# A change to a kernel

A Trainium2 kernel in raw Bass. Each change is traced through the code before it is run; then its result is given, and at the end why.

## The inputs

From the reference program:

~~~python
kernel_name = 'mk_early_fusion_d1_tok_img256_r4_fdeaf4'
~~~

The reference program's inputs, by name, type and shape:

~~~text
x: float32 [8, 64, 128, 64]
txt: float32 [8, 32, 64]
L0_tok_W: float32 [64, 1152]
L0_attn_w_qkv: float32 [192, 64]
L0_attn_w_proj: float32 [64, 64]
L0_attn_b_proj: float32 [64]
L0_ffn_gate_w: float32 [64, 8]
L0_ffn_gate_b: float32 [8]
L0_ffn_W1: float32 [8, 64, 128]
L0_ffn_b1: float32 [8, 128]
L0_ffn_W2: float32 [8, 128, 64]
L0_ffn_b2: float32 [8, 64]
~~~

## The kernel

This version passes the check below. Parts that the changes do not touch are left out, as marked.

~~~python
from contextlib import ExitStack
import concourse.bass as bass
# ... lines 3 to 8 stand in the diff
P = 128
B, C, T, V = 8, 64, 128, 64
TXT = 32
D = 64
# ... lines 13 to 15 left out
IMG = V * NPATCH
L = IMG + TXT
H, DH = 4, 16
E, HID = 8, 128
PAIRS = B // 2
CH = L // 3
NCH = 3
QTP = IMG // P + 1
LP = QTP * P
KT = IMG // P
HALF = IMG // 2
SCALE = float(DH) ** -0.5
EPS = 1e-5
ROWS = 6 * DH
UNITS = NCH * (1 + KT * H)
# ... lines 31 to 34 left out
C_ID, C_CENTRE, C_MEAN, C_DEN, C_FOLD, C_DFT, C_ORDER, C_TAIL = 0, 128, 256, 384, 512, 576, 592, 600
C_COLS = 632
# ... lines 37 to 44 stand in the diff
PV_LAG = 2 * H
# ... lines 46 to 53 stand in the diff
            return ctx.enter_context(nc.sbuf_tensor(name, shape, dt))
        def bank(name):
            return ctx.enter_context(nc.psum_tensor(name, [P, 512], F32))
        def sem(name):
            return ctx.enter_context(nc.semaphore(name))
        cw_dram = nc.dram_tensor("gates_by_expert", [E, B * L], F32, kind="Internal").ap()
        cst = sb("cst", [P, C_COLS])
        ident = cst[:, C_ID:C_ID + P]
        centre = cst[:, C_CENTRE:C_CENTRE + P]
        mean = cst[:, C_MEAN:C_MEAN + P]
# ... lines 64 to 82 left out
        banks = [bank(f"bank{i}") for i in range(8)]
# ... lines 84 to 89 left out
        preset = sem("preset")
        setup_psum = sem("setup_psum")
        setup_done = sem("setup_done")
# ... lines 93 to 101 stand in the diff
        part2_done = sem("part2_done")
        part3_done = sem("part3_done")
        w_split = sem("w_split")
# ... lines 105 to 121 left out
        def sb1(name, shape, dt=F32):
            return phase1.enter_context(nc.sbuf_tensor(name, shape, dt))
        xt = [sb1(f"x{i}", [P, NPATCH + 1, 4, V]) for i in range(2)]
        text_in = sb1("text_in", [TXT, 2, D])
        h_new = sb1("h_new", [P, L])
# ... lines 127 to 135 stand in the diff
        qs = [sb1(f"q_stack{i}", [P, H, LP], BF16) for i in range(2)]
        ks = [sb1(f"k_stack{i}", [P, H, LP], BF16) for i in range(2)]
        v_tiles = [sb1(f"v_tiles{i}", [P, KT, H, 32]) for i in range(2)]
# ... lines 139 to 151 left out
        recip = sb1("recip", [P, L])
# ... lines 153 to 162 left out
        def side_steps(u, stages, b, par, q, g):
            ahead = q + 1 if par else q + 2
            order = []
            if u == 0:
                for i in range(2):
                    if "finish" in stages:
                        order.append(("spread", i, b - 1, 1 - par, q, g))
                    if "values" in stages:
# ... lines 171 to 178 stand in the diff
                                             ("finish", AT_FINISH, b - 1, 1 - par, q),
                                             ("tokenise", AT_TOKENISE, None, None, q + 2),
                                             ("shift", [AT_SHIFT], b + 1, 1 - par, q + 1),
# ... lines 182 to 197 left out
        def run_phase1(eng, attend_unit, side, after_slot):
            def slot(b, par, q, g, stages):
                for u in range(UNITS):
                    attend_unit(b, par, u, g)
                    for step in side_steps(u, stages, b, par, q, g):
                        side(*step)
                after_slot(b, par)
            for i in range(USES["tokenise"]):
# ... lines 206 to 212 stand in the diff
                side("stack", i, 0, 0, 0, 0)
            for i in range(USES["values"]):
                side("values", i, 0, 0, 0, g_values0)
# ... lines 216 to 235 left out
        def at_least(eng, s, value):
            if not isinstance(value, int) or value > 0:
                eng.wait_ge(s, value)
        def full(eng, i, g):
            eng.wait_ge(side_full, g + i + 1)
            return side_bank
# ... lines 242 to 261 stand in the diff
                def load_x(pair):
                    for bp in range(2):
                        src = x[bass.ds(2 * pair + bp, 1)].rearrange("o c t v -> (o c) t v")
                        for th in range(2):
# ... lines 266 to 269 left out
                            sp.dma_start(xt[bp][part, NPATCH, :, :],
                                         src[:, T - 1:T, :].broadcast_to([C, 4, V])).then_inc(x_loaded, 16)
# ... lines 272 to 304 left out
                def side(stage, i, t, par, pair, g):
                    if (stage, i) == ("spread", 0):
                        sp.wait_ge(o_free, NCH * (t + 1))
                        sp.dma_start(den[:, :], ot[par][DH:P:32, :]).then_inc(den_moved, 16)
                    elif stage == "spread":
                        sp.wait_ge(recip_done, t + 1)
                        sp.dma_start(recip_rows[DH:P:32, :], den[:, :]).then_inc(recip_moved, 16)
                    elif (stage, i) == ("stack", 0):
                        attended, split = UNITS * (t - 1), NCH * (t + 1)
                        at_least(sp, scores_ready, attended)
                        sp.wait_ge(part1_done, split)
                        sp.wait_ge(part2_done, split)
                        sp.wait_ge(part3_done, split)
                        stack_parts(par, range(3))
                    elif stage == "stack":
                        stack_parts(par, range(3, 6))
                    elif stage == "shift":
                        sp.wait_ge(shift_step, 3 * (t + 1))
                        for n in range(3):
# ... lines 324 to 330 stand in the diff
                        load_x(1)
                    elif stage == "tokenise" and isinstance(pair, int) and pair == 0 and i == 3:
                        freed(sp, 2, g)
                        sp.dma_start(h_res[:, :], h_new[:, :]).then_inc(h_copied, 16)
                    elif stage == "finish" and i == 5 and par == 1:
                        freed(sp, 5, g)
                        sp.dma_start(h2_all[:, bass.ds(pair, 1), :].rearrange("p o l -> p (o l)"), h_res[:, :])\
# ... lines 338 to 356 stand in the diff
                                                ALU.subtract).then_inc(part3_done, 1)
                    elif stage == "finish" and i % 2 == 0:
                        freed(pool, i, g)
                        c = i // 2
                        nc.gpsimd.tensor_tensor(on[:, chunk[c]], ot[par][:, chunk[c]], recip[:, chunk[c]], ALU.mult)\
                          .then_inc(on_ready, 1)
                run_phase1(nc.gpsimd, lambda b, par, u, g: None, side, lambda b, par: None)
            @block.scalar
            def _(act):
                act.wait_ge(setup_psum, 1)
                nc.scalar.activation(qkT[:, :], banks[0][:, 0:P], ACT.Copy)
                act.wait_ge(preset, 2)
                for i in range(2):
                    rows = slice(D * i, D * i + D)
                    nc.scalar.activation(vT[rows, i, :], banks[0][rows, P:P + D], ACT.Copy)
                nc.scalar.activation(biases[:, :], banks[0][:, 2 * P:2 * P + E + E // 2], ACT.Copy)
                nc.scalar.activation(projT[:, :], banks[0][:, P + D:P + 2 * D], ACT.Copy).then_inc(setup_done, 1)
                def evacuate_o(b, par, qc):
                    act.wait_ge(o_ready, NCH * b + qc + 1)
                    nc.scalar.activation(ot[par][:, chunk[qc]], o_bank[:, 0:CH], ACT.Copy).then_inc(o_free, 1)
# ... lines 377 to 390 left out
                def side(stage, i, t, par, pair, g):
                    if stage == "project":
                        bank = full(act, i, g)
                        at_least(act, stacked, 16 * 12 * t)
                        nc.scalar.activation(qk_part[0][:, chunk[i]], bank[:, 0:CH], ACT.Copy).then_inc(part1_done, 1)
                    elif stage == "values":
                        bank = full(act, i, g)
                        if i == 0:
                            nc.scalar.activation(v_tiles[par][:, :, :, 0:DH].rearrange("p k h d -> p (k h) d"),
                                                 bank[:, :].rearrange("p (k d) -> p k d", d=DH), ACT.Copy)\
                              .then_inc(side_free, 1)
                        else:
                            for h in range(H):
                                rows = slice(32 * h, 32 * h + 32)
                                last = nc.scalar.activation(v_tail[par][rows, 32 * h:32 * h + DH], bank[rows, 0:DH], ACT.Copy)
                            last.then_inc(side_free, 1)
                    elif stage == "tokenise" and i in (0, 2):
                        bank = full(act, i, g)
                        at_least(act, h_copied, 16 * pair)
                        cols, n = (slice(0, HALF), HALF) if i == 0 else (slice(IMG, L), TXT)
                        nc.scalar.activation(h_new[:, cols], bank[:, 0:n], ACT.Copy).then_inc(side_free, 1)
                    elif stage == "tokenise" and 3 <= i < 6:
                        c = i - 3
                        bank = full(act, i, g)
                        nc.scalar.activation(xc[:, chunk[c]], bank[:, 0:CH], ACT.Copy)
                        nc.scalar.activation(sq[:, chunk[c]], bank[:, 0:CH], ACT.Square).then_inc(side_free, 1)
# ... lines 417 to 437 stand in the diff
                        nc.vector.memset(v_tail[i][32 * h:32 * h + 32, 32 * h + DH:32 * h + DH + 1], 1.0)\
                          .then_inc(preset, 1)
                dve.wait_ge(setup_psum, 2)
                nc.vector.tensor_copy(tok_m[:, :, :].rearrange("p k d -> p d k"),
                                      banks[1][:, :].rearrange("p (d k) -> p d k", k=8)).then_inc(setup_done, 1)
                def side(stage, i, t, par, pair, g):
# ... lines 444 to 452 stand in the diff
                        src = max_bank[i % 3]
                        if i < 2 * QT:
# ... lines 455 to 465 left out
                        if i == MAXU - 1:
# ... lines 467 to 470 left out
                            for h in range(H):
                                rows, col = slice(32 * h, 32 * h + 32), QTP * h + KT
# ... lines 473 to 475 left out
                    elif stage == "shift":
# ... lines 477 to 481 left out
                        nc.vector.tensor_tensor(m_rest[:, :], src, m_part[:, 0, :], ALU.subtract)\
                          .then_inc(side_free, 1)
# ... lines 484 to 488 left out
                    elif stage == "project":
                        dve.wait_ge(part1_done, NCH * t + i + 1)
                        at_least(dve, part3_done, NCH * t)
                        at_least(dve, stacked, 16 * 12 * t)
                        nc.vector.tensor_tensor(qk_rest[:, chunk[i]], side_bank[:, 0:CH], qk_part[0][:, chunk[i]],
                                                ALU.subtract).then_inc(side_free, 1)
                        freed(dve, i, g)
                        nc.vector.tensor_copy(qk_part[1][:, chunk[i]], qk_rest[:, chunk[i]]).then_inc(part2_done, 1)
                    elif stage == "tokenise" and i == 1:
# ... lines 498 to 507 stand in the diff
                            bank = full(dve, i, g)
                            rows = slice(D * par, D * par + D)
                            dve.wait_ge(h_copied, 16 * (pair + 1))
                            dve.wait_ge(ffn_loaded, 16 * N_FFN)
                            nc.vector.scalar_tensor_tensor(out=h_res[rows, chunk[c]], in0=bank[rows, 0:CH],
                                                           scalar=proj_bias[rows, :], in1=h_res[rows, chunk[c]],
                                                           op0=ALU.add, op1=ALU.add).then_inc(side_free, 1)
                def attend_unit(b, par, u, g):
                    if not (isinstance(b, int) and b == B - 1 and u == UNITS // 2):
                        return
# ... lines 518 to 524 stand in the diff
                    dve.wait_ge(w_split, 2)
                    v.tensor_copy(w10[:, :, :], rest).then_inc(w_split, 1)
# ... lines 527 to 535 left out
            def _(pe):
# ... lines 537 to 541 left out
                nc.tensor.transpose(banks[0][:, 2 * P:2 * P + E + E // 2], bias_in[:, :],
                                    ident[0:E + E // 2, 0:E + E // 2]).then_inc(setup_psum, 1)
# ... lines 544 to 593 left out
                def side(stage, i, t, par, pair, g):
                    rows = None if par is None else slice(D * par, D * par + D)
                    if stage == "maxima":
# ... lines 597 to 601 left out
                        if i < 2 * QT:
                            h, qt = divmod(i // 2, KT)
                            last = nc.tensor.matmul(bank[:, :], qs[par][0:ROWS, h, P * qt:P * qt + P],
                                                    ks[par][0:ROWS, h, HALF * (i % 2):HALF * (i % 2) + HALF],
                                                    start=True, stop=True)
                        elif i < 2 * QT + 2:
                            for j in range(16):
                                h, qt = divmod(16 * (i - 2 * QT) + j, KT)
                                last = nc.tensor.matmul(bank[:, TXT * j:TXT * j + TXT], qs[par][0:ROWS, h, P * qt:P * qt + P],
                                                        ks[par][0:ROWS, h, IMG:L], start=True, stop=True)
                        else:
                            c = i - 2 * QT - 2
                            for h in range(H):
                                last = nc.tensor.matmul(bank[32 * h:32 * h + 32, 0:CH], qs[par][0:ROWS, h, IMG:L],
                                                        ks[par][0:ROWS, h, chunk[c]], start=True, stop=True)
                        last.then_inc(max_scores, 1)
                        return
                    if stage == "embed":
                        half, part = i
                        if part == 0:
                            if half == 0:
                                pe.wait_ge(x_loaded, 16 * X_DMAS * (pair + 1))
# ... lines 624 to 630 stand in the diff
                    if stage == "shift":
                        pe.wait_ge(neg_max, t + 1)
                        nc.tensor.matmul(bank[:, 0:P], negm[:, 0, :], ident, start=True, stop=False,
                                         skip_group_check=True)
# ... lines 635 to 642 stand in the diff
                            for tile in range(KT):
                                last = nc.tensor.matmul(bank[:, D * tile:D * tile + D], xn[:, P * tile:P * tile + P],
                                                        vT[:, par, :], start=True, stop=True)
                        else:
                            for h in range(H):
                                last = nc.tensor.matmul(bank[32 * h:32 * h + 32, 0:DH], xn[:, IMG:L],
                                                        vT[:, par, DH * h:DH * h + DH], start=True, stop=True)
                    elif stage == "tokenise":
                        if i < 2:
                            last = embed(i, 3)
                        elif i == 2:
                            last = nc.tensor.matmul(bank[:, 0:TXT], text_in[:, :, :].rearrange("t b d -> t (b d)"),
# ... lines 655 to 663 stand in the diff
                            pe.wait_ge(recip_moved, 16 * (t + 1))
                        if i % 2 == 0:
                            last = nc.tensor.matmul(bank[:, 0:CH], den_sel, recip_rows[:, chunk[c]], start=True, stop=True)
                        else:
                            pe.wait_ge(on_ready, NCH * t + c + 1)
                            last = nc.tensor.matmul(bank[rows, 0:CH], projT[:, :], on[:, chunk[c]], start=True, stop=True)
                    last.then_inc(side_full, 1)
# ... lines 671 to 680 left out
        total = sb("total", [P, TILES, 1])
        cw_t = sb("cw_t", [P, P])
# ... lines 683 to 690 stand in the diff
        h2 = [sb(f"h2_{i}", [D, L]) for i in range(2)]
        hid = sb("hid", [P, 4, CH])
        prod = sb("prod", [P, 4, CH])
        acc = sb("acc", [P, 2, L])
        outs = [sb(f"outs{i}", [P, KT, D]) for i in range(2)]
# ... lines 696 to 704 stand in the diff
        gate_step = sem("gate_step")
        gate_exp = sem("gate_exp")
# ... lines 707 to 716 left out
        out_stored = sem("out_stored")
        zeroed = sem("zeroed")
# ... lines 719 to 735 stand in the diff
                for m in range(2 * YPB):
                    bp, place = divmod(m, YPB)
                    c, k = divmod(place, 4)
                    if not step_first:
                        product(2 * n + bp, bp, c, k, n)
                    for name, i in [] if ends else AT_NORM.get(m, []):
                        norm_step(name, i, n + 1)
# ... lines 743 to 749 stand in the diff
                for name, i in AT_NORM[m]:
                    norm_step(name, i, 0)
            pair(0)
            with eng.Fori(1, PAIRS - 1) as n:
# ... lines 754 to 760 stand in the diff
            return ap.broadcast_to([P, TILES, E])
        with nc.Block() as block:
            @block.sync
            def _(sp):
                def stack(p):
                    sp.wait_ge(x_split, 3 * p + 3)
                    for bp in range(2):
                        rows = slice(D * bp, D * bp + D)
# ... lines 769 to 771 left out
                def store_gates(p):
                    sp.wait_ge(norm_read, NORM_FILLS * (p + 1))
                    for bp in range(2):
                        first = L * (2 * p + bp)
                        sp.dma_start(cw_dram[:, first:first + IMG].rearrange("e (t j) -> t e j", t=KT),
                                     cw_t[D * bp:D * bp + D, :]).then_inc(cw_stored, 16)
# ... lines 778 to 814 left out
            def _(pool):
                def product(b, bp, c, k, n):
# ... lines 817 to 826 left out
                    if k == 3:
                        if c == 0:
                            pool.wait_ge(h2_loaded[bp], 16 * (n + 1))
# ... lines 830 to 844 stand in the diff
                    for e in (2 * k, 2 * k + 1):
                        act.wait_ge(hid_full, KPB * b + E * c + e + 1)
# ... lines 847 to 849 left out
                def norm_step(name, i, p):
                    if name == "centre":
                        if i == 0:
                            at_least(act, x_split, 3 * p)
                        act.wait_ge(norm_full, NORM_FILLS * p + i + 1)
# ... lines 855 to 868 stand in the diff
                        act.wait_ge(gate_step, CHOICE * p + 2)
                        nc.scalar.activation(gate_e[:, :, :], gate_e[:, :, :], ACT.Exp).then_inc(gate_exp, 1)
                def evacuate_out(b, bp, fills):
                    act.wait_ge(out_full, b + 1)
                    nc.scalar.activation(outs[bp][:, :, :].rearrange("p t c -> p (t c)"), banks[6][:, :], ACT.Copy)
                    nc.scalar.activation(out_tail[bp][:, :], banks[7][0:TXT, 0:D], ACT.Copy).then_inc(out_read, 1)
                run_phase2(nc.scalar, product, norm_step, evacuate_out)
                evacuate_out(B - 1, 1, 0)
            @block.vector
            def _(dve):
# ... lines 879 to 885 stand in the diff
                def product(b, bp, c, k, n):
                    if (c, k) == (0, 0):
# ... lines 888 to 890 left out
                    v.scalar_tensor_tensor(out=prod[:, k, :], in0=banks[4 + k % 2][:, 0:CH], scalar=b2_sb[:, k:k + 1],
                                           in1=cwb[bp][:, k, chunk[c]], op0=ALU.add, op1=ALU.mult).then_inc(y_read, 1)
                lg = logits[:, :, :]
                CHOOSE = [
# ... lines 895 to 909 left out
                    lambda: v.reciprocal(total[:, :, :], total[:, :, :]),
                    lambda: v.tensor_tensor(hit[:, :, :], hit[:, :, :], gate_e[:, :, :], ALU.mult),
# ... lines 912 to 931 stand in the diff
                        for bp in range(2):
                            v.tensor_tensor(logits[:, KT * bp:KT * bp + KT, :],
                                            bank[:, 0:P].rearrange("p (t b e) -> p b t e", b=2, e=E)[:, bp],
                                            gate_bias[:, :].unsqueeze(1).broadcast_to([P, KT, E]), ALU.add)
                        v.tensor_tensor(logits[0:TXT, 2 * KT:TILES, :],
                                        bank[0:TXT, P:P + 2 * E].rearrange("p (b e) -> p b e", e=E),
                                        gate_bias[0:TXT, :].unsqueeze(1).broadcast_to([TXT, 2, E]), ALU.add)\
                          .then_inc(norm_read, 1)
                    elif name == "choose":
                        if i == 0:
                            dve.wait_ge(norm_read, NORM_FILLS * p + GATES + 1)
# ... lines 943 to 948 left out
                    elif name == "split":
# ... lines 950 to 952 left out
                        elif i == 1:
                            dve.wait_ge(x_split, 3 * p + 1)
                            ins = v.tensor_copy(x_part[1][:, :], x_rest[:, :])
                        else:
                            dve.wait_ge(x_split, 3 * p + 2)
                            ins = v.tensor_tensor(x_part[2][:, :], x_rest[:, :], x_part[1][:, :], ALU.subtract)
                        ins.then_inc(x_split, 1)
# ... lines 960 to 967 stand in the diff
                def experts_out(b, bp, c, k):
                    pe.wait_ge(gelu_done, KPB * b + E * c + 2 * k + 2)
                    at_least(pe, y_read, YPB * b + 4 * c + k - 1)
                    for o in range(2):
                        e = 2 * k + o
                        last = nc.tensor.matmul(banks[4 + k % 2][D * o:D * o + D, 0:CH], w2_sb[:, e, :],
                                                hid[:, e % 4, :], start=True, stop=True)
                    last.then_inc(y_full, 1)
                def product(b, bp, c, k, n):
# ... lines 977 to 980 left out
                    for e in (2 * k, 2 * k + 1):
                        at_least(pe, gelu_done, KPB * b + E * c + e - 3)
                        for i, (w, xs) in enumerate(((w01, x01), (w10, x01), (w20, x02))):
                            last = nc.tensor.matmul(banks[e % 4][:, 0:CH], w[:, e, :],
                                                    xs[:, bass.ds(b, 1), chunk[c]].rearrange("p o l -> p (o l)"),
                                                    start=(i == 0), stop=(i == 2))
                        last.then_inc(hid_full, 1)
# ... lines 988 to 990 left out
                        experts_out(b, bp, c - 1, 3)
# ... lines 992 to 1016 stand in the diff
                        last = nc.tensor.matmul(bank[0:TXT, P:P + 2 * E], y2[:, IMG:L],
                                                gate_pair[:, :, :].rearrange("p b e -> p (b e)"), start=True, stop=True)
                    else:
                        pe.wait_ge(gate_step, CHOICE * (p + 1))
                        nc.tensor.transpose(bank[:, 0:P], hit[:, 0:2 * KT, :].rearrange("p t e -> p (t e)"), ident)
                        last = nc.tensor.transpose(bank[0:2 * E, P:P + TXT],
                                                   hit[0:TXT, 2 * KT:TILES, :].rearrange("p t e -> p (t e)"),
                                                   ident[0:TXT, 0:TXT])
                    last.then_inc(norm_full, 1)
                def fold_batch(b, bp, fills):
                    pe.wait_ge(norm_read, fills)
                    at_least(pe, out_read, b)
                    pe.wait_ge(summed, YPB * (b + 1))
                    for t in range(KT):
                        nc.tensor.matmul(banks[6][:, D * t:D * t + D], acc[:, bp, P * t:P * t + P], fold,
# ... lines 1032 to 1038 stand in the diff
def constants():
    import numpy as np
# ... lines 1041 to 1068 left out
~~~

## The check

Each version is built for the chip and then run in the instruction-level simulator with its race detector on. The run must end, and the outputs must be finite and agree with the reference within bounds. A version can fail by a data race, a semaphore race, a deadlock, NaN or inf, wrong values, a read of memory that it has not written, or a refusal by the build. The simulator fills memory that was never written with NaN and refuses most reads of bytes that still belong to an earlier tile.

## Change 1, to the kernel above

~~~diff
--- before.py
+++ after.py
@@ -3,6 +3,7 @@
 from concourse import mybir
 F32 = mybir.dt.float32
 BF16 = mybir.dt.bfloat16
+I32 = mybir.dt.int32
 ALU = mybir.AluOpType
 ACT = mybir.ActivationFunctionType
 AX = mybir.AxisListType
@@ -37,8 +38,7 @@
 AT_VALUES = [0, 3]
 AT_RECIP = 5
 AT_FINISH = [14, 17, 20, 23, 26, 29]
-AT_TOKENISE = [42, 47, 50, 53, 56, 59, 62, 65, 68]
-AT_REFINE = 80
+AT_TOKENISE = [42, 47, 50, 53, 56, 59, 62, 66, 69, 72]
 FIRST_MAX = 14
 AT_SHIFT = FIRST_MAX + 71
 AT_PROJECT = [90, 93, 96]
@@ -46,8 +46,8 @@
 N_SETUP = 11
 SHIFT_DMAS = 3
 N_FFN = 8
-PRESETS = 20
-USES = {"tokenise": 9, "project": 3, "values": 2, "shift": 1, "finish": 6}
+PRESETS = 21
+USES = {"tokenise": 10, "project": 3, "values": 2, "shift": 1, "finish": 6}
 def build(nc, x, txt, tok_w, w_qkv, w_proj, b_proj, gate_w, gate_b, w1, b1, w2, b2, consts, out):
     with ExitStack() as ctx:
         def sb(name, shape, dt=F32):
@@ -93,9 +93,8 @@
         x_loaded = sem("x_loaded")
         side_full = sem("side_full")
         side_free = sem("side_free")
-        rstd_act = sem("rstd_act")
-        rstd_dve = sem("rstd_dve")
-        xn_ready = sem("xn_ready")
+        roots_step = sem("roots_step")
+        roots2_step = sem("roots2_step")
         h_copied = sem("h_copied")
         h_stored = sem("h_stored")
         part1_done = sem("part1_done")
@@ -127,9 +126,8 @@
         h_res = sb1("h_res", [P, L])
         xc = sb1("xc", [P, L])
         sq = sb1("sq", [P, L])
-        var = sb1("var", [P, L])
-        rstd = sb1("rstd", [P, L])
-        rstd_sq = sb1("rstd_sq", [P, L])
+        roots = sb1("roots", [P, 2 * KT + 2])
+        root_work = sb1("root_work", [P, 2, 2 * KT + 2])
         xn = sb1("xn", [P, L])
         qk_part = [sb1(f"qk_part{i}", [P, L], BF16) for i in range(3)]
         qk_rest = sb1("qk_rest", [P, L])
@@ -171,8 +169,6 @@
                         order.append(("stack", i, b + 1, 1 - par, q + 1, g))
             if u == AT_RECIP and "finish" in stages:
                 order.append(("recip", 0, b - 1, 1 - par, q, g))
-            if u == AT_REFINE and "tokenise" in stages:
-                order.append(("refine", 0, None, None, q + 2, g))
             if u == 0 and "load" in stages:
                 order.append(("load", 0, None, None, q + 2, g))
             for stage, at, t, tpar, pair in (("values", AT_VALUES, b + 1, 1 - par, q + 1),
@@ -206,7 +202,6 @@
                 for j in range(3 if i < 2 else 0):
                     side("embed", (i, j), None, None, 0, 0)
                 side("tokenise", i, None, None, 0, 0)
-            side("refine", 0, None, None, 0, 0)
             for i in range(USES["project"]):
                 side("project", i, 0, 0, 0, USES["tokenise"])
             for i in range(2):
@@ -242,20 +237,49 @@
         def freed(eng, i, g):
             at_least(eng, side_free, g + i + 1)
         X_DMAS = 9
+        ROOT_STEPS = 12
         chunk = [slice(c * CH, (c + 1) * CH) for c in range(NCH)]
-        def guess_rstd(act, var, rstd, rstd_sq, n, done):
-            nc.scalar.activation(rstd_sq[:, :], var[:, :], ACT.Ln).then_inc(done, 1)
-            act.wait_ge(done, 3 * n + 1)
-            nc.scalar.activation(rstd[:, :], rstd_sq[:, :], ACT.Exp, scale=-0.5).then_inc(done, 1)
-            act.wait_ge(done, 3 * n + 2)
-            nc.scalar.activation(rstd_sq[:, :], rstd[:, :], ACT.Square).then_inc(done, 1)
-        def refine_rstd(dve, var, rstd, rstd_sq, c, n, guessed, done):
-            dve.wait_ge(guessed, 3 * n + 3)
-            nc.vector.scalar_tensor_tensor(out=rstd_sq[:, chunk[c]], in0=var[:, chunk[c]], scalar=-0.5,
-                                           in1=rstd_sq[:, chunk[c]], op0=ALU.mult, op1=ALU.mult).then_inc(done, 1)
-            dve.wait_ge(done, 2 * (NCH * n + c) + 1)
-            nc.vector.scalar_tensor_tensor(out=rstd[:, chunk[c]], in0=rstd_sq[:, chunk[c]], scalar=1.5,
-                                           in1=rstd[:, chunk[c]], op0=ALU.add, op1=ALU.mult).then_inc(done, 1)
+        NORM_TILES = [slice(P * t, min(P * t + P, L)) for t in range(KT + 1)]
+        WIDE = 3 * P
+        wide = [slice(WIDE * i, min(WIDE * i + WIDE, L)) for i in range(NCH)]
+        def token_variances(bank, squares):
+            for t, tokens in enumerate(NORM_TILES):
+                rows = slice(0, tokens.stop - tokens.start)
+                last = nc.tensor.matmul(bank[rows, 2 * t:2 * t + 2], squares[:, tokens], mean[:, 0:P:D],
+                                        start=True, stop=True)
+            return last
+        def inverse_roots(dve, y, work, bank, done, n):
+            v, t = work[:, 0, :], work[:, 1, :]
+            base = ROOT_STEPS * n
+            full, tail = slice(0, 2 * KT), slice(2 * KT, 2 * KT + 2)
+            nc.vector.tensor_scalar(v[:, full], bank[:, full], EPS, None, ALU.add).then_inc(done, 1)
+            nc.vector.tensor_scalar(v[0:TXT, tail], bank[0:TXT, tail], EPS, None, ALU.add).then_inc(done, 1)
+            dve.wait_ge(done, base + 2)
+            nc.vector.tensor_scalar(t.bitcast(I32), v.bitcast(I32), 1, None, ALU.arith_shift_right).then_inc(done, 1)
+            dve.wait_ge(done, base + 3)
+            nc.vector.tensor_scalar(y.bitcast(I32), t.bitcast(I32), -1, 0x5F3759DF, ALU.mult, ALU.add).then_inc(done, 1)
+            step = base + 4
+            for newton in range(3):
+                dve.wait_ge(done, step)
+                nc.vector.tensor_tensor(t, y, y, ALU.mult).then_inc(done, 1)
+                dve.wait_ge(done, step + 1)
+                nc.vector.scalar_tensor_tensor(out=t, in0=v, scalar=-0.5, in1=t, op0=ALU.mult, op1=ALU.mult)\
+                  .then_inc(done, 1)
+                dve.wait_ge(done, step + 2)
+                last = nc.vector.scalar_tensor_tensor(out=y, in0=t, scalar=1.5, in1=y, op0=ALU.add, op1=ALU.mult)
+                if newton < 2:
+                    last.then_inc(done, 1)
+                step += 3
+            return last
+        def spread_roots(bank, roots, i):
+            for t in range(3 * i, 3 * i + 3):
+                tokens = NORM_TILES[t]
+                n = tokens.stop - tokens.start
+                for bp in range(2):
+                    last = nc.tensor.matmul(bank[D * bp:D * bp + D, tokens.start - WIDE * i:tokens.stop - WIDE * i],
+                                            roots[0:n, 2 * t + bp:2 * t + bp + 1].broadcast_to([n, D]),
+                                            ident[0:n, 0:n], start=True, stop=True)
+            return last
         with nc.Block() as block:
             @block.sync
             def _(sp):
@@ -324,7 +348,7 @@
                             row = slice(ROWS + n, ROWS + n + 1)
                             sp.dma_start(qs[par][row, :, :], m_part[:, n, :]).then_inc(shifted, 16)
                     elif stage == "load":
-                        sp.wait_ge(xn_ready, pair)
+                        sp.wait_ge(side_free, g)
                         load_x(pair)
                     elif stage == "tokenise" and isinstance(pair, int) and pair == 0 and i == 2:
                         sp.wait_ge(side_full, 3)
@@ -338,19 +362,13 @@
                           .then_inc(h_stored, 16)
                         sp.wait_ge(h_stored, 16 * (pair + 1))
                         if not (isinstance(t, int) and t == B - 1):
-                            sp.wait_ge(xn_ready, pair + 2)
                             sp.dma_start(h_res[:, :], h_new[:, :]).then_inc(h_copied, 16)
                 run_phase1(nc.sync, attend_unit, side, lambda b, par: None)
                 sp.wait_ge(ffn_loaded, 16 * N_FFN)
             @block.gpsimd
             def _(pool):
                 def side(stage, i, t, par, pair, g):
-                    if stage == "refine":
-                        for c in range(NCH):
-                            pool.wait_ge(rstd_dve, 2 * (NCH * pair + c + 1))
-                            last = nc.gpsimd.tensor_tensor(xn[:, chunk[c]], xc[:, chunk[c]], rstd[:, chunk[c]], ALU.mult)
-                        last.then_inc(xn_ready, 1)
-                    elif stage == "project":
+                    if stage == "project":
                         pool.wait_ge(part2_done, NCH * t + i + 1)
                         at_least(pool, stacked, 16 * 12 * t)
                         nc.gpsimd.tensor_tensor(qk_part[2][:, chunk[i]], qk_rest[:, chunk[i]], qk_part[1][:, chunk[i]],
@@ -417,21 +435,19 @@
                     elif stage == "finish" and i % 2 == 0:
                         bank = full(act, i, g)
                         nc.scalar.activation(recip[:, chunk[i // 2]], bank[:, 0:CH], ACT.Copy).then_inc(side_free, 1)
-                    elif stage == "tokenise" and i == 8:
-                        freed(act, 8, g)
-                        guess_rstd(act, var, rstd, rstd_sq, pair, rstd_act)
                 run_phase1(nc.scalar, attend_unit, side, lambda b, par: evacuate_o(b, par, NCH - 1))
             @block.vector
             def _(dve):
                 nc.vector.memset(proj_in[:, :, :], 0.0).then_inc(preset, 1)
                 nc.vector.memset(vT[:, :, :], 0.0).then_inc(preset, 1)
+                nc.vector.memset(root_work[:, :, :], 1.0).then_inc(preset, 1)
                 for i in range(2):
                     nc.vector.memset(v_tiles[i][:, :, :, :], 0.0).then_inc(preset, 1)
                     nc.vector.memset(v_tail[i][:, :], 0.0).then_inc(preset, 1)
                     nc.vector.memset(ks[i][ROWS:ROWS + 3, :, :], 1.0).then_inc(preset, 1)
                 nc.vector.memset(negm[:, :, :], 0.0).then_inc(preset, 1)
                 nc.vector.memset(recip_rows[:, :], 0.0).then_inc(preset, 1)
-                dve.wait_ge(preset, 10)
+                dve.wait_ge(preset, 11)
                 for i in range(2):
                     nc.vector.memset(v_tiles[i][:, :, :, DH:DH + 1], 1.0).then_inc(preset, 1)
                     for h in range(H):
@@ -444,9 +460,6 @@
                     if stage == "recip":
                         dve.wait_ge(den_moved, 16 * (t + 1))
                         nc.vector.reciprocal(den[:, :], den[:, :]).then_inc(recip_done, 1)
-                    elif stage == "refine":
-                        for c in range(NCH):
-                            refine_rstd(dve, var, rstd, rstd_sq, c, pair, rstd_act, rstd_dve)
                     elif stage == "maxima":
                         n = MAXU * t + i
                         dve.wait_ge(max_scores, n + 1)
@@ -498,10 +511,12 @@
                         bank = full(dve, i, g)
                         at_least(dve, h_copied, 16 * pair)
                         nc.vector.tensor_copy(h_new[:, HALF:IMG], bank[:, :]).then_inc(side_free, 1)
-                    elif stage == "tokenise" and i >= 6:
-                        c = i - 6
-                        bank = full(dve, i, g)
-                        nc.vector.tensor_scalar(var[:, chunk[c]], bank[:, 0:CH], EPS, None, ALU.add).then_inc(side_free, 1)
+                    elif stage == "tokenise" and i == 6:
+                        inverse_roots(dve, roots[:, :], root_work, full(dve, i, g), roots_step, pair).then_inc(side_free, 1)
+                    elif stage == "tokenise" and i > 6:
+                        bank, tokens = full(dve, i, g), wide[i - 7]
+                        nc.vector.tensor_tensor(xn[:, tokens], xc[:, tokens], bank[:, 0:tokens.stop - tokens.start],
+                                                ALU.mult).then_inc(side_free, 1)
                     elif stage == "finish":
                         c = i // 2
                         if i % 2 == 1:
@@ -518,7 +533,6 @@
                     rest = xc[:, 0:E * HID].rearrange("p (e n) -> p e n", e=E)
                     low, high = slice(0, D), slice(D, P)
                     v = nc.vector
-                    dve.wait_ge(xn_ready, PAIRS)
                     v.tensor_copy(w01[:, :, :], w1_sb[:, :, :]).then_inc(w_split, 1)
                     dve.wait_ge(w_split, 1)
                     v.tensor_tensor(rest, w1_sb[:, :, :], w01[:, :, :], ALU.subtract).then_inc(w_split, 1)
@@ -624,7 +638,7 @@
                             freed(pe, half - 1, g)
                         embed(half, part)
                         return
-                    if stage in ("spread", "stack", "load", "recip", "refine"):
+                    if stage in ("spread", "stack", "load", "recip"):
                         return
                     bank = side_bank
                     freed(pe, i - 1, g)
@@ -635,8 +649,6 @@
                         last = nc.tensor.matmul(bank[:, 0:TXT], negm[:, 1, :], cst[:, C_TAIL:C_TAIL + TXT],
                                                 start=False, stop=True, skip_group_check=True)
                     elif stage == "project":
-                        if i == 0:
-                            pe.wait_ge(xn_ready, pair + 1)
                         last = nc.tensor.matmul(bank[:, 0:CH], qkT[rows, :], xn[rows, chunk[i]], start=True, stop=True)
                     elif stage == "values":
                         if i == 0:
@@ -655,9 +667,10 @@
                                                     ident[0:TXT, 0:TXT], start=True, stop=True)
                         elif i < 6:
                             last = nc.tensor.matmul(bank[:, 0:CH], centre, h_new[:, chunk[i - 3]], start=True, stop=True)
+                        elif i == 6:
+                            last = token_variances(bank, sq)
                         else:
-                            freed(pe, i - 3, g)
-                            last = nc.tensor.matmul(bank[:, 0:CH], mean, sq[:, chunk[i - 6]], start=True, stop=True)
+                            last = spread_roots(bank, roots, i - 7)
                     elif stage == "finish":
                         c = i // 2
                         if i == 0:
@@ -683,8 +696,9 @@
         cw_tail = sb("cw_tail", [2 * E, TXT])
         x01 = sb("x01", [P, B, L], BF16)
         x02 = sb("x02", [P, B, L], BF16)
-        y2, xc2, sq2, var2 = sb("y2", [P, L]), sb("xc2", [P, L]), sb("sq2", [P, L]), sb("var2", [P, L])
-        rstd2, rstd2_sq = sb("rstd2", [P, L]), sb("rstd2_sq", [P, L])
+        y2, xc2, sq2 = sb("y2", [P, L]), sb("xc2", [P, L]), sb("sq2", [P, L])
+        roots2 = sb("roots2", [P, 2 * KT + 2])
+        root_work2 = sb("root_work2", [P, 2, 2 * KT + 2])
         x_part = [sb(f"x_part{i}", [P, L], BF16) for i in range(3)]
         x_rest = sq2
         cwb = [sb(f"cwb{i}", [P, E // 2, L]) for i in range(2)]
@@ -696,9 +710,6 @@
         out_tail = [sb(f"out_tail{i}", [TXT, D]) for i in range(2)]
         norm_full = sem("norm_full")
         norm_read = sem("norm_read")
-        rstd2_act = sem("rstd2_act")
-        rstd2_dve = sem("rstd2_dve")
-        y2_ready = sem("y2_ready")
         x_part0 = sem("x_part0")
         x_split = sem("x_split")
         x_stacked = sem("x_stacked")
@@ -719,17 +730,16 @@
         X_STACKS = 8
         KPB = NCH * E
         YPB = KPB // 2
-        NORM_FILLS = 2 * NCH + 2
-        GATES, TURN = 2 * NCH, 2 * NCH + 1
+        NORM_FILLS = 2 * NCH + 3
+        ROOTS, GATES, TURN = NCH, 2 * NCH + 1, 2 * NCH + 2
         CHOICE = 17
         order = cst[:, C_ORDER:C_ORDER + E]
         AT_NORM = {0: [("centre", 0)], 1: [("centre", 1)], 2: [("centre", 2)],
-                   3: [("mean", 0)], 4: [("mean", 1)], 5: [("mean", 2)], 6: [("ln", 0)], 7: [("exp", 0)],
-                   9: [("refine", 0)], 10: [("refine", 1)], 11: [("refine", 2)], 13: [("gates", 0)],
-                   14: [("choose", 0), ("split", 0)], 15: [("choose", 1), ("split", 1)],
-                   16: [("choose", 2), ("split", 2)], 17: [("choose", 3)], 18: [("choose", 4)], 19: [("choose", 5)],
-                   20: [("turn", 0)]}
-        FOLD_LAST, FOLD_FIRST = 6, 21
+                   3: [("roots", 0)], 5: [("scale", 0)], 6: [("scale", 1)], 7: [("scale", 2)], 9: [("gates", 0)],
+                   10: [("split", 0), ("choose", 0)], 11: [("split", 1), ("choose", 1)],
+                   12: [("split", 2), ("choose", 2)], 13: [("choose", 3)], 14: [("choose", 4)], 15: [("choose", 5)],
+                   16: [("turn", 0)]}
+        FOLD_LAST, FOLD_FIRST = 8, 20
         def run_phase2(eng, product, norm_step, fold_batch, step_first=False):
             def pair(n):
                 ends = isinstance(n, int) and n == PAIRS - 1
@@ -743,7 +753,7 @@
                     if step_first:
                         product(2 * n + bp, bp, c, k, n)
                     if m == FOLD_LAST and not (isinstance(n, int) and n == 0):
-                        fold_batch(2 * n - 1, 1, NORM_FILLS * (n + 1) + (0 if ends else 2 * NCH))
+                        fold_batch(2 * n - 1, 1, NORM_FILLS * (n + 1) + (0 if ends else GATES))
                     if m == FOLD_FIRST:
                         fold_batch(2 * n, 0, NORM_FILLS * (n + 1) + (0 if ends else NORM_FILLS))
             for m in sorted(AT_NORM):
@@ -754,7 +764,7 @@
                 pair(n)
             pair(PAIRS - 1)
         def norm_bank(p, fill):
-            return banks[fill] if isinstance(p, int) and p == 0 else banks[7]
+            return banks[fill % 8] if isinstance(p, int) and p == 0 else banks[7]
         def over_slots(ap):
             return ap.unsqueeze(1).broadcast_to([P, TILES, E])
         def over_experts(ap):
@@ -830,15 +840,7 @@
                         pool.wait_ge(summed, first + 3)
                         nc.gpsimd.tensor_tensor(acc[0:D, bp, chunk[c]], acc[0:D, bp, chunk[c]], h2[bp][:, chunk[c]],
                                                 ALU.add).then_inc(summed, 1)
-                def norm_step(name, i, p):
-                    if name == "refine":
-                        if i == 0:
-                            at_least(pool, x_split, 3 * p)
-                            at_least(pool, norm_full, NORM_FILLS * p)
-                        pool.wait_ge(rstd2_dve, 3 * (NCH * p + i + 1))
-                        nc.gpsimd.tensor_tensor(y2[:, chunk[i]], xc2[:, chunk[i]], rstd2[:, chunk[i]], ALU.mult)\
-                          .then_inc(y2_ready, 1)
-                run_phase2(nc.gpsimd, product, norm_step, lambda b, bp, fills: None, step_first=True)
+                run_phase2(nc.gpsimd, product, lambda name, i, p: None, lambda b, bp, fills: None, step_first=True)
             @block.scalar
             def _(act):
                 def product(b, bp, c, k, n):
@@ -855,14 +857,8 @@
                         src = norm_bank(p, i)[:, 0:CH]
                         nc.scalar.activation(xc2[:, chunk[i]], src, ACT.Copy)
                         nc.scalar.activation(sq2[:, chunk[i]], src, ACT.Square).then_inc(norm_read, 1)
-                    elif name == "ln":
-                        act.wait_ge(norm_read, NORM_FILLS * p + 2 * NCH)
-                        nc.scalar.activation(rstd2_sq[:, :], var2[:, :], ACT.Ln).then_inc(rstd2_act, 1)
-                    elif name == "exp":
-                        act.wait_ge(rstd2_act, 2 * p + 1)
-                        nc.scalar.activation(rstd2[:, :], rstd2_sq[:, :], ACT.Exp, scale=-0.5).then_inc(rstd2_act, 1)
                     elif name == "gates":
-                        act.wait_ge(y2_ready, NCH * p + NCH)
+                        act.wait_ge(norm_read, NORM_FILLS * p + GATES)
                         at_least(act, x_stacked, 16 * X_STACKS * p)
                         nc.scalar.activation(x_part[0][:, :], y2[:, :], ACT.Copy).then_inc(x_part0, 1)
                     elif (name, i) == ("choose", 1):
@@ -879,7 +875,8 @@
                 v = nc.vector
                 v.memset(logits[:, :, :], 0.0).then_inc(zeroed, 1)
                 v.memset(gate_pair[:, :, :], 0.0).then_inc(zeroed, 1)
-                dve.wait_ge(zeroed, 2)
+                v.memset(root_work2[:, :, :], 1.0).then_inc(zeroed, 1)
+                dve.wait_ge(zeroed, 3)
                 for bp in range(2):
                     rows = slice(D * bp, D * bp + D)
                     v.tensor_copy(gate_pair[rows, bp, :], gate_sb[rows, :]).then_inc(zeroed, 1)
@@ -912,20 +909,15 @@
                     lambda: v.tensor_tensor(hit[:, :, :], hit[:, :, :], over_experts(total[:, :, :]), ALU.mult),
                 ]
                 def norm_step(name, i, p):
-                    if name == "mean":
-                        dve.wait_ge(norm_full, NORM_FILLS * p + NCH + i + 1)
-                        v.tensor_scalar(var2[:, chunk[i]], norm_bank(p, NCH + i)[:, 0:CH], EPS, None, ALU.add)\
+                    if name == "roots":
+                        dve.wait_ge(norm_full, NORM_FILLS * p + ROOTS + 1)
+                        inverse_roots(dve, roots2[:, :], root_work2, norm_bank(p, ROOTS), roots2_step, p).then_inc(norm_read, 1)
+                    elif name == "scale":
+                        fill, tokens = ROOTS + 1 + i, wide[i]
+                        dve.wait_ge(norm_full, NORM_FILLS * p + fill + 1)
+                        v.tensor_tensor(y2[:, tokens], xc2[:, tokens],
+                                        norm_bank(p, fill)[:, 0:tokens.stop - tokens.start], ALU.mult)\
                           .then_inc(norm_read, 1)
-                    elif name == "refine":
-                        dve.wait_ge(rstd2_act, 2 * p + 2)
-                        c, done = chunk[i], 3 * (NCH * p + i)
-                        v.tensor_tensor(rstd2_sq[:, c], rstd2[:, c], rstd2[:, c], ALU.mult).then_inc(rstd2_dve, 1)
-                        dve.wait_ge(rstd2_dve, done + 1)
-                        v.scalar_tensor_tensor(out=rstd2_sq[:, c], in0=var2[:, c], scalar=-0.5, in1=rstd2_sq[:, c],
-                                               op0=ALU.mult, op1=ALU.mult).then_inc(rstd2_dve, 1)
-                        dve.wait_ge(rstd2_dve, done + 2)
-                        v.scalar_tensor_tensor(out=rstd2[:, c], in0=rstd2_sq[:, c], scalar=1.5, in1=rstd2[:, c],
-                                               op0=ALU.add, op1=ALU.mult).then_inc(rstd2_dve, 1)
                     elif name == "gates":
                         dve.wait_ge(norm_full, NORM_FILLS * p + GATES + 1)
                         bank = norm_bank(p, GATES)
@@ -960,8 +952,9 @@
                     elif name == "turn":
                         dve.wait_ge(norm_full, NORM_FILLS * p + TURN + 1)
                         at_least(dve, cw_stored, 16 * 3 * p)
-                        v.tensor_copy(cw_t[:, :], banks[7][:, 0:P])
-                        v.tensor_copy(cw_tail[:, :], banks[7][0:2 * E, P:P + TXT]).then_inc(norm_read, 1)
+                        bank = norm_bank(p, TURN)
+                        v.tensor_copy(cw_t[:, :], bank[:, 0:P])
+                        v.tensor_copy(cw_tail[:, :], bank[0:2 * E, P:P + TXT]).then_inc(norm_read, 1)
                 run_phase2(nc.vector, product, norm_step, lambda b, bp, fills: None, step_first=True)
             @block.tensor
             def _(pe):
@@ -992,25 +985,24 @@
                     elif bp > 0 or not (isinstance(n, int) and n == 0):
                         experts_out(b - 1, 1 - bp, NCH - 1, 3)
                 def norm_step(name, i, p):
-                    fill = {"centre": i, "mean": NCH + i, "gates": GATES, "turn": TURN}.get(name)
+                    fill = {"centre": i, "roots": ROOTS, "scale": ROOTS + 1 + i, "gates": GATES, "turn": TURN}.get(name)
                     if fill is None:
                         return
                     bank = norm_bank(p, fill)
-                    if not (isinstance(p, int) and p == 0):
-                        pe.wait_ge(norm_read, NORM_FILLS * p + fill)
-                    elif name == "mean":
-                        pe.wait_ge(norm_read, NCH)
+                    if not (isinstance(p, int) and p == 0 and name in ("centre", "scale") and i > 0):
+                        at_least(pe, norm_read, NORM_FILLS * p + fill)
                     if name == "centre":
                         if i == 0:
                             at_least(pe, out_read, 2 * p - 3)
                         last = nc.tensor.matmul(bank[:, 0:CH], centre,
                                                 h2_all[:, bass.ds(p, 1), chunk[i]].rearrange("p o l -> p (o l)"),
                                                 start=True, stop=True)
-                    elif name == "mean":
-                        last = nc.tensor.matmul(bank[:, 0:CH], mean, sq2[:, chunk[i]], start=True, stop=True)
+                    elif name == "roots":
+                        last = token_variances(bank, sq2)
+                    elif name == "scale":
+                        last = spread_roots(bank, roots2, i)
                     elif name == "gates":
                         at_least(pe, out_read, 2 * p - 2)
-                        pe.wait_ge(y2_ready, NCH * p + NCH)
                         for t in range(KT):
                             nc.tensor.matmul(bank[:, 2 * E * t:2 * E * t + 2 * E], y2[:, P * t:P * t + P],
                                              gate_pair[:, :, :].rearrange("p b e -> p (b e)"), start=True, stop=True)
@@ -1032,7 +1024,7 @@
                                          start=True, stop=True)
                     nc.tensor.matmul(banks[7][0:TXT, 0:D], acc[:, bp, IMG:L], fold, start=True, stop=True)\
                       .then_inc(out_full, 1)
-                pe.wait_ge(zeroed, 4)
+                pe.wait_ge(zeroed, 5)
                 run_phase2(nc.tensor, product, norm_step, fold_batch)
                 experts_out(B - 1, 1, NCH - 1, 3)
                 fold_batch(B - 1, 1, NORM_FILLS * PAIRS)
~~~

### Trace

1. The hunks in order.
- `I32` is added.
- `AT_TOKENISE` gets ten entries and `AT_REFINE` goes. `PRESETS` becomes 21 and `USES["tokenise"]` becomes 10.
- Semaphores `rstd_act`, `rstd_dve`, `xn_ready` are replaced by `roots_step`, `roots2_step`.
- `var`, `rstd`, `rstd_sq` are replaced by `roots` [128, 2*KT+2] and `root_work` [128, 2, 2*KT+2].
- The refine stage goes. Helpers `token_variances`, `inverse_roots`, `spread_roots` are added.
- SP: `load` waits on `side_free`, and the `xn_ready` wait before the `h_res` copy goes.
- Pool and ACT lose their rstd work. DVE gains a memset and tokenise steps 6 to 9. PE gets fills 6 to 9.
- Phase 2: `NORM_FILLS` is 9, ROOTS 3, GATES 7, TURN 8. `AT_NORM`, `FOLD_LAST` and `FOLD_FIRST` move.
- `norm_bank` becomes `banks[fill % 8]`, and turn reads `norm_bank(p, TURN)`. `zeroed` counts 5.

2. Shapes. `h_new[:, HALF:IMG]` takes a whole 512-column bank, so IMG=1024, KT=8, L=1056, CH=352. `NORM_TILES` is eight tiles of 128 and one of 32. `wide` is 0:384, 384:768, 768:1056. Roots have 18 columns. `spread_roots` i=2 covers t=6,7,8 and ends at bank column 288. All fit one bank.

3. Are the small matmuls right? `squares[:, tokens]` against `mean[:, 0:P:D]` picks columns 0 and 64 and gives [n, 2]. The old use put each half's mean on that half's partitions, so these are the two batch means. The spread multiplies a broadcast root column by identity, giving out[m, j] = root[j] on partitions 0:64 or 64:128. Each matmul is a complete group with disjoint live data. The Trainium skill on PSUM says `first_mm` clears bits and not data, so earlier columns survive. Closed.

4. Root arithmetic. `done` counts 2 for v, 1 for the shift, 1 for the guess, then 3+3+2, making 12 = `ROOT_STEPS`. The waits are base+2, +3, then 4,5,6, 7,8,9, 10,11,12. Each read follows its producer. Could the fp32 ALU spoil the integer guess? The VectorE page says int operands are converted and exact only below 2^24. Near 1.6e9 the rounding is about 64 to 128 units, tiny for a guess, and three Newton steps absorb it. The shift stands alone in raw-bit mode. Rows 32:128 of the tail columns hold 1.0 from the memset, so no NaN arises.

5. Presets. The memsets before the wait are proj_in, vT, root_work, six in the loop, negm and recip_rows: 11. The later ones are 2*(1+4)=10, total 21. ACT's `preset >= 2` still means proj_in and vT, since root_work is third.

6. Phase 1 buffers. PE fill 6 waits `side_free >= g+6`, so all three `sq` chunks are written. Fill 7 waits g+7, set by the last Newton step, so `roots` is ready. DVE writes `xn` under fills 7, 8, 9. The prologue project has g=10 and waits `side_free >= 10`, which replaces `xn_ready`. Older PE reads of `xn` precede fill 7 in PE order, and DVE waits for that fill. `xc` is read by DVE before the next pair's fills let ACT overwrite it.

7. Removed waits on SP. The `h_res` copy keeps `freed(sp, 5, g)`, and every earlier fill's release lies below that count, including the `h_new` writes. For `load`, g is the count at the slot's start, covering fills of earlier slots, the embeds' pair among them. The slot table is partly left out, but the old `xn_ready >= pair` demanded the same earlier pairs. The removed `dve.wait_ge(xn_ready, PAIRS)` guarded Pool's reads of `xc`. Those reads are now DVE's own, followed by waits on later fills.

8. Phase 2 loop counts. PE centre waits 9p, roots 9p+3, scale 9p+4 to 9p+6, gates 9p+7, turn 9p+8. ACT's x_part0 copy waits 9p+7, after the three `y2` writes. At m=8 exactly seven fills of pair n+1 are done, matching `GATES`. The gates step at m=9 waits `out_read >= 2p-2` = 2n, which the fold at m=8 supplies. At m=20 the count is 9(n+1)+9, matching. `zeroed` is 3 memsets plus 2 copies = 5.

9. Sharing of `sq2` and `x_rest`: ACT centre waits `x_split >= 3p`. Split 0 follows DVE's wait on the gates fill, after PE's variance read. DVE reads and writes `y2` itself, and PE's gates read precedes the `norm_full` that DVE awaits.

10. The p=0 prologue uses many banks. Centre takes 0,1,2; roots 3; scale 4,5,6; gates 7; turn 8 % 8 = 0. Before the change turn was fill 7 in bank 7. On bank 0, ACT's centre read is covered by `norm_read >= 8` before the transposes.

11. Who next writes bank 0? After turn, PE enters `pair(0)`. With `step_first=False` it runs `product(0, 0, 0, 0, 0)` first, which issues `nc.tensor.matmul(banks[e % 4][:, 0:CH], ...)` with e=0, into bank 0 on all partitions. Meanwhile DVE, released by turn's `norm_full`, runs `v.tensor_copy(cw_t[:, :], bank[:, 0:P])` and the `cw_tail` copy from bank 0. What makes PE wait for `norm_read >= 9`?
- `at_least(pe, gelu_done, 0 + 0 + 0 - 3)` is negative, so it emits nothing.
- The next printed `norm_read` wait is the centre step for p=1, after product 0.
- The fold's wait is later still and protected the old bank 7, not bank 0.

12. Could the product's input close it? The operands x01 and x02 come from SP's `stack`, which waits `x_split >= 3*p + 3`. The splits are at m=10 to 12, before turn at m=16, so stacking can finish without turn having been read. It does cover the other prologue reads of banks 0 to 3 (centre and roots), which precede the splits; only turn falls outside. The opening lines of PE's `product` and SP's sequence are left out. A `norm_read` wait there would save it, but the old layout needed none, and the change does not touch those lines.

13. Effect. Both accesses hit bank 0, the same quadrants and overlapping columns: 0:128 and 128:160 against 0:352. The Trainium skill on PSUM states that a TensorE write beside a VectorE read in one bank and quadrant raises `PSUM_COLLISION`, and a late read would take expert sums as gates. `step_first=True` on DVE only orders DVE with itself.

14. Weighing. Counts, shapes, legality and phase 1 hand-overs close. The fault met first is the wrap of turn to bank 0 against the first hidden matmul, with no printed wait between DVE's read and PE's write. The forecast is a data race, with doubt left for the unprinted opening lines of `product`.

Verdict before the run: it fails with a data race (chance of passing: 37 in 100).

### Result

The version failed with a data race.

~~~text
PsumBankConflict: PSUM bank conflict (core 0): PE WRITE(bank0) and the earlier DVE READ(bank0) both use PSUM bank 0, partitions 0-31, and nothing orders them: the earlier instruction is DVE instruction #847 and engine PE is only synchronized with DVE instructions through #845.
Prior Instruction I-9900 : DVE TensorCopy out=[dt.float32@cw_tail_set:[[32, 16], [1, 32]]] in=[dt.float32@bank0_set+128:[[512, 16], [1, 32]]]  update:S[norm_read]++1
Current Instruction I-10491 :  PE Matmult wait:S[w_split]>=7 out=[dt.float32@bank0_set:[[512, 128], [1, 352]]] in=[dt.bfloat16@x01_set:[[8448, 128], [1, 352]], dt.bfloat16@w01_set:[[1024, 128], [1, 128]]] start_tensor_calc=True stop_tensor_calc=False tile_size=(128, 128) tile_position=(0, 0) 
~~~

## Trying a fix

Step 11 found it. DVE #847 is turn's `cw_tail` copy from bank 0; the PE matmul on `x01` and `w01` is `product`'s first, synchronized only through DVE #845. `banks[fill % 8]` wraps `TURN` to bank 0; bank 7 has the protecting waits.

~~~diff
--- before.py
+++ after.py
@@ -765,5 +765,5 @@
             pair(PAIRS - 1)
         def norm_bank(p, fill):
-            return banks[fill % 8] if isinstance(p, int) and p == 0 else banks[7]
+            return banks[min(fill, 7)] if isinstance(p, int) and p == 0 else banks[7]
         def over_slots(ap):
             return ap.unsqueeze(1).broadcast_to([P, TILES, E])
~~~

Prologue turn now shares bank 7 with gates. Its transposes already wait for `norm_read` 8, after the gates reads, and the centre fill of pair 1 waits for 9, after both turn copies. Product never writes bank 7. Banks 0 to 6 are read before count 7. No count or allocation changes. What remains is a later fault that the first stop hid, perhaps in the moved folds or the left-out SP order. Chance of passing: 87 in 100.

The patched version passed the check.

The pass confirms that turn in bank 7, with the printed waits, removes the conflict in the simulator; the patched version was not run on a chip. The patch cures the fault and keeps the new fills. It gives up only a separate bank for the prologue's turn, whose transposes waited for `norm_read` 8 anyway. A PE wait for `norm_read` at `NORM_FILLS` before the first product would be another place to mend.

## Why change 1 failed

Before the change turn was fill 7, so it used bank 7, which the products do not touch. PE's next write there, the centre fill for p=1, waits on `norm_read`, as does the later fold.

The deciding rule is in the message and the Trainium skill's PSUM page: a TensorE write and a VectorE read in one bank and quadrant must be ordered. On a chip an overlap raises `PSUM_COLLISION` and can corrupt the read; not run there.

The trace in hindsight. Steps 10 to 12 decided it and hold. Step 12 left open whether the unprinted lines of `product` or of SP's stacking supply the order; the result settles that they do not. Step 7 rested partly on the slot table that is left out, and step 12 on the left-out opening of `product`. The pass of the patched version shows that the other hand-overs of the change hold together in the simulator; it tested no hunk alone.

To carry over. When a change adds a fill to a sequence that maps fills to PSUM banks, recompute the bank of every fill, and for each one that moved find the last accesses of the new bank before the fill and the next access after it, and what orders each against the fill's own write and reads.
